# Slot at which the first two layers gather their per-tile condition and LoRA rows

A Trainium2 kernel in Tile, reviewed for correctness before it was run.

## The reference

~~~python
import numpy as np
import jax
import jax.numpy as jnp
def _softmax(x, axis=-1):
    return jax.nn.softmax(x, axis=axis)
def _gelu(x):
    return jax.nn.gelu(x, approximate=True)
def _silu(x):
    return jax.nn.silu(x)
def _sigmoid(x):
    return jax.nn.sigmoid(x)
def _layernorm(x, axis=-1, eps=1e-05):
    m = jnp.mean(x, axis=axis, keepdims=True)
    v = jnp.var(x, axis=axis, keepdims=True)
    return (x - m) / jnp.sqrt(v + eps)
def _scatter_add(tgt, idx, src, axis=0):
    return tgt.at[idx].add(src)
def _segment_sum(src, seg, n):
    return jax.ops.segment_sum(src, seg, n)
kernel_name = 'mk_cond_resid_d4_seqx_r8_33adcc'
def setup_inputs(seed: int=0):
    np.random.seed(seed)
    _w = jnp.asarray
    def _rec_inputs():
        import jax
        import jax.numpy as jnp
        _rk = jax.random.key(seed)
        x = -7.109e-05 + 0.9999 * jax.random.normal(jax.random.fold_in(_rk, 1), (64, 32, 512), jnp.float32)
        _lenS = 32 - jax.random.randint(jax.random.fold_in(_rk, 7), (64,), 0, max(1, 32 // 4) + 1, jnp.int32)
        _lenS2 = 32 - jax.random.randint(jax.random.fold_in(_rk, 8), (64,), 0, max(1, 32 // 4) + 1, jnp.int32)
        itok_B_0_15 = jax.random.randint(jax.random.fold_in(_rk, 11), (64,), 0, 16, jnp.int32)
        itok_B_6_15 = jax.random.randint(jax.random.fold_in(_rk, 12), (64,), 6, 16, jnp.int32)
        itok_Bx16_0_63 = jax.random.randint(jax.random.fold_in(_rk, 13), (64, 16), 0, 64, jnp.int32)
        itok_B_207_1644 = jax.random.randint(jax.random.fold_in(_rk, 14), (64,), 207, 1645, jnp.int32)
        return (x, itok_B_0_15, itok_B_6_15, itok_Bx16_0_63, itok_B_207_1644)
    x, itok_B_0_15, itok_B_6_15, itok_Bx16_0_63, itok_B_207_1644 = _rec_inputs()
    def _L0_cond_setup():
        import jax, jax.numpy as jnp
        import numpy as np
        B, C, T = (64, 32, 512)
        S, D = (16, 32)
        key = jax.random.key(seed)
        k1, k2, k3 = jax.random.split(key, 3)
        x = jax.random.normal(k1, (B, C, T), dtype=jnp.float32)
        condition = jax.random.randint(k2, (B,), 0, S, dtype=jnp.int64)
        bound = float(np.sqrt(6.0 / C))
        weights = jax.random.uniform(k3, (S, C, D), dtype=jnp.float32, minval=-bound, maxval=bound)
        return {'x': x, 'condition': condition, 'weights': weights}
    _L0_cond_all = _L0_cond_setup()
    _L0_cond_in = {k: v for k, v in _L0_cond_all.items() if k in ('weights',)}
    del _L0_cond_all
    def _L1_cond_setup():
        import jax, jax.numpy as jnp
        import numpy as np
        B, S, D_IN, D_OUT = (4, 256, 512, 512)
        RANK, MAX_LORAS = (16, 32)
        key = jax.random.key(seed)
        ks = jax.random.split(key, 6)
        x = jax.random.normal(ks[0], (B, S, D_IN), dtype=jnp.float32)
        adapter_ids = jax.random.randint(ks[1], (B,), 0, MAX_LORAS)
        base_weight = jax.random.normal(ks[2], (D_OUT, D_IN), dtype=jnp.float32) * D_IN ** (-0.5)
        base_bias = jax.random.normal(ks[3], (D_OUT,), dtype=jnp.float32) * 0.01
        lora_A_w = jax.random.normal(ks[4], (MAX_LORAS, RANK, D_IN), dtype=jnp.float32) * D_IN ** (-0.5)
        lora_B_w = jax.random.normal(ks[5], (MAX_LORAS, D_OUT, RANK), dtype=jnp.float32) * RANK ** (-0.5)
        return {'x': x, 'adapter_ids': adapter_ids, 'base_weight': base_weight, 'base_bias': base_bias, 'lora_A_w': lora_A_w, 'lora_B_w': lora_B_w}
    _L1_cond_all = _L1_cond_setup()
    _L1_cond_in = {k: v for k, v in _L1_cond_all.items() if k in ('base_weight', 'base_bias', 'lora_A_w', 'lora_B_w')}
    del _L1_cond_all
    def _L2_cond_setup():
        import jax, jax.numpy as jnp
        import numpy as np
        B, S, HID = (4, 128, 512)
        D, HQ, HK = (128, 32, 8)
        PAGES, PSIZE, NPP = (64, 32, 16)
        THETA = 10000.0
        EPS = 1e-06
        SCALE = 1.0 / float(np.sqrt(D))
        def _rmsnorm(t, w):
            var = jnp.mean(t * t, axis=-1, keepdims=True)
            return t * jax.lax.rsqrt(var + EPS) * w
        def _rope(t, pos):
            inv_freq = 1.0 / THETA ** (jnp.arange(0, D, 2, dtype=jnp.float32) / D)
            freqs = pos[..., None].astype(jnp.float32) * inv_freq
            cos = jnp.cos(freqs)[:, :, None, :]
            sin = jnp.sin(freqs)[:, :, None, :]
            t1, t2 = (t[..., :D // 2], t[..., D // 2:])
            return jnp.concatenate([t1 * cos - t2 * sin, t2 * cos + t1 * sin], axis=-1)
        key = jax.random.key(seed)
        ks = jax.random.split(key, 10)
        x = jax.random.normal(ks[0], (B, S, HID), jnp.float32)
        Wq = jax.random.normal(ks[1], (HQ * D, HID), jnp.float32) * 0.02
        Wk = jax.random.normal(ks[2], (HK * D, HID), jnp.float32) * 0.02
        Wv = jax.random.normal(ks[3], (HK * D, HID), jnp.float32) * 0.02
        Wo = jax.random.normal(ks[4], (HID, HQ * D), jnp.float32) * 0.02
        q_norm_w = jax.random.uniform(ks[5], (D,), jnp.float32)
        k_norm_w = jax.random.uniform(ks[6], (D,), jnp.float32)
        k_cache = jax.random.normal(ks[7], (PAGES, PSIZE, HK, D), jnp.float32)
        v_cache = jax.random.normal(ks[8], (PAGES, PSIZE, HK, D), jnp.float32)
        block_table = jnp.arange(B * NPP, dtype=jnp.int32).reshape(B, NPP)
        cache_seqlens = jax.random.randint(ks[9], (B,), 0, 475).astype(jnp.int32)
        return dict(x=x, Wq=Wq, Wk=Wk, Wv=Wv, Wo=Wo, q_norm_w=q_norm_w, k_norm_w=k_norm_w, k_cache=k_cache, v_cache=v_cache, block_table=block_table, cache_seqlens=cache_seqlens)
    _L2_cond_all = _L2_cond_setup()
    _L2_cond_in = {k: v for k, v in _L2_cond_all.items() if k in ('Wq', 'Wk', 'Wv', 'Wo', 'q_norm_w', 'k_norm_w', 'k_cache', 'v_cache')}
    del _L2_cond_all
    def _L3_cond_setup():
        import jax, jax.numpy as jnp
        import numpy as np
        NUM_CONDITIONS = 16
        IN_CH = 32
        OUT_CH = 32
        B = 64
        T = 512
        key = jax.random.key(seed)
        k_x, k_w, k_c = jax.random.split(key, 3)
        x = jax.random.normal(k_x, (B, IN_CH, T), dtype=jnp.float32)
        bound = float(np.sqrt(6.0 / IN_CH))
        weights = jax.random.uniform(k_w, (NUM_CONDITIONS, IN_CH, OUT_CH), dtype=jnp.float32, minval=-bound, maxval=bound)
        condition = jax.random.randint(k_c, (B,), 0, NUM_CONDITIONS, dtype=jnp.int64)
        return {'x': x, 'weights': weights, 'condition': condition}
    _L3_cond_all = _L3_cond_setup()
    _L3_cond_in = {k: v for k, v in _L3_cond_all.items() if k in ('weights',)}
    del _L3_cond_all
    return {'x': x, 'itok_B_0_15': itok_B_0_15, 'itok_B_6_15': itok_B_6_15, 'itok_Bx16_0_63': itok_Bx16_0_63, 'itok_B_207_1644': itok_B_207_1644, 'L0_cond_weights': _L0_cond_in['weights'], 'L1_cond_base_weight': _L1_cond_in['base_weight'], 'L1_cond_base_bias': _L1_cond_in['base_bias'], 'L1_cond_lora_A_w': _L1_cond_in['lora_A_w'], 'L1_cond_lora_B_w': _L1_cond_in['lora_B_w'], 'L2_cond_Wq': _L2_cond_in['Wq'], 'L2_cond_Wk': _L2_cond_in['Wk'], 'L2_cond_Wv': _L2_cond_in['Wv'], 'L2_cond_Wo': _L2_cond_in['Wo'], 'L2_cond_q_norm_w': _L2_cond_in['q_norm_w'], 'L2_cond_k_norm_w': _L2_cond_in['k_norm_w'], 'L2_cond_k_cache': _L2_cond_in['k_cache'], 'L2_cond_v_cache': _L2_cond_in['v_cache'], 'L3_cond_weights': _L3_cond_in['weights']}
def reference(x, itok_B_0_15, itok_B_6_15, itok_Bx16_0_63, itok_B_207_1644, L0_cond_weights, L1_cond_base_weight, L1_cond_base_bias, L1_cond_lora_A_w, L1_cond_lora_B_w, L2_cond_Wq, L2_cond_Wk, L2_cond_Wv, L2_cond_Wo, L2_cond_q_norm_w, L2_cond_k_norm_w, L2_cond_k_cache, L2_cond_v_cache, L3_cond_weights):
    import jax
    import jax.numpy as jnp
    def _L0_cond_ref(x, condition, weights):
        import jax, jax.numpy as jnp
        import numpy as np
        B, C, T = (64, 32, 512)
        S, D = (16, 32)
        W = weights[condition]
        return jnp.einsum('bct,bcd->bdt', x, W)
    def _L1_cond_ref(x, adapter_ids, base_weight, base_bias, lora_A_w, lora_B_w):
        import jax, jax.numpy as jnp
        import numpy as np
        B, S, D_IN, D_OUT = (4, 256, 512, 512)
        RANK, MAX_LORAS = (16, 32)
        result = jnp.einsum('bsd,od->bso', x, base_weight) + base_bias
        A = lora_A_w[adapter_ids]
        Bw = lora_B_w[adapter_ids]
        h = jnp.einsum('bsd,brd->bsr', x, A)
        lora_out = jnp.einsum('bsr,bor->bso', h, Bw)
        result = result + lora_out
        return result.astype(x.dtype)
    def _L2_cond_ref(x, Wq, Wk, Wv, Wo, q_norm_w, k_norm_w, k_cache, v_cache, block_table, cache_seqlens):
        import jax, jax.numpy as jnp
        import numpy as np
        B, S, HID = (4, 128, 512)
        D, HQ, HK = (128, 32, 8)
        PAGES, PSIZE, NPP = (64, 32, 16)
        THETA = 10000.0
        EPS = 1e-06
        SCALE = 1.0 / float(np.sqrt(D))
        def _rmsnorm(t, w):
            var = jnp.mean(t * t, axis=-1, keepdims=True)
            return t * jax.lax.rsqrt(var + EPS) * w
        def _rope(t, pos):
            inv_freq = 1.0 / THETA ** (jnp.arange(0, D, 2, dtype=jnp.float32) / D)
            freqs = pos[..., None].astype(jnp.float32) * inv_freq
            cos = jnp.cos(freqs)[:, :, None, :]
            sin = jnp.sin(freqs)[:, :, None, :]
            t1, t2 = (t[..., :D // 2], t[..., D // 2:])
            return jnp.concatenate([t1 * cos - t2 * sin, t2 * cos + t1 * sin], axis=-1)
        bsz, seqlen, _ = x.shape
        q = jnp.einsum('bsd,ed->bse', x, Wq).reshape(bsz, seqlen, HQ, D)
        k = jnp.einsum('bsd,ed->bse', x, Wk).reshape(bsz, seqlen, HK, D)
        v = jnp.einsum('bsd,ed->bse', x, Wv).reshape(bsz, seqlen, HK, D)
        q = _rmsnorm(q, q_norm_w)
        k = _rmsnorm(k, k_norm_w)
        pos = cache_seqlens[:, None] + jnp.arange(seqlen)[None, :]
        q = _rope(q, pos)
        k = _rope(k, pos)
        L = NPP * PSIZE
        kc = k_cache[block_table].reshape(bsz, L, HK, D)
        vc = v_cache[block_table].reshape(bsz, L, HK, D)
        k_all = jnp.concatenate([kc, k], axis=1)
        v_all = jnp.concatenate([vc, v], axis=1)
        valid_c = jnp.arange(L)[None, :] < cache_seqlens[:, None]
        valid = jnp.concatenate([valid_c, jnp.ones((bsz, seqlen), dtype=bool)], axis=1)
        rep = HQ // HK
        k_all = jnp.repeat(k_all, rep, axis=2)
        v_all = jnp.repeat(v_all, rep, axis=2)
        scores = jnp.einsum('bqhd,bkhd->bhqk', q, k_all) * SCALE
        scores = jnp.where(valid[:, None, None, :], scores, -1e+30)
        probs = jax.nn.softmax(scores, axis=-1)
        o = jnp.einsum('bhqk,bkhd->bqhd', probs, v_all)
        o = o.reshape(bsz, seqlen, HQ * D)
        return jnp.einsum('bse,de->bsd', o, Wo)
    def _L3_cond_ref(x, weights, condition):
        import jax, jax.numpy as jnp
        import numpy as np
        NUM_CONDITIONS = 16
        IN_CH = 32
        OUT_CH = 32
        B = 64
        T = 512
        W = weights[condition]
        return jnp.einsum('bct,bcd->bdt', x, W)
    x = x + _L0_cond_ref(x, itok_B_0_15, L0_cond_weights)
    x = x + _L1_cond_ref(x, itok_B_6_15, L1_cond_base_weight, L1_cond_base_bias, L1_cond_lora_A_w, L1_cond_lora_B_w)
    x = x + _L2_cond_ref(x, L2_cond_Wq, L2_cond_Wk, L2_cond_Wv, L2_cond_Wo, L2_cond_q_norm_w, L2_cond_k_norm_w, L2_cond_k_cache, L2_cond_v_cache, itok_Bx16_0_63, itok_B_207_1644)
    x = x + _L3_cond_ref(x, L3_cond_weights, itok_B_0_15)
    return x
_drawn_inputs = setup_inputs
def setup_inputs(seed=0):
    import zlib
    import numpy as np
    out = dict(_drawn_inputs(seed))
    spreads = {}
    factors = {'L1_cond_base_bias': 8.0,
     'L2_cond_Wq': 4.15,
     'L2_cond_Wk': 8.0,
     'L2_cond_Wv': 8.0,
     'L2_cond_q_norm_w': 7.211,
     'L2_cond_k_norm_w': 8.0,
     'L2_cond_k_cache': 4.24}
    for name, (base, spread) in spreads.items():
        noise = np.random.default_rng([zlib.crc32(name.encode()), seed]).standard_normal(out[name].shape)
        drawn = base * np.exp(spread * noise) if base else spread * noise
        out[name] = jnp.asarray(drawn.astype(out[name].dtype))
    for name, factor in factors.items():
        out[name] = (out[name] * factor).astype(out[name].dtype)
    return out
~~~

## The kernel before

This version gave wrong values:

~~~text
output 0 (64, 32, 512): relative error 1.087e+00 (under 2e-2 is asked for); farthest at (31, 4, 432): -30.07704734802246 for 41.12711715698242
~~~

Parts that the change does not touch are left out, as marked.

~~~python
import math
from contextlib import ExitStack
import numpy as np
import concourse.bass as bass
import concourse.tile as tile
from concourse import mybir
from concourse._compat import with_exitstack
from concourse.masks import make_identity
F32 = mybir.dt.float32
I32 = mybir.dt.int32
AF = mybir.ActivationFunctionType
ALU = mybir.AluOpType
AX = mybir.AxisListType
PSUM = bass.MemoryType.PSUM
DRAM = bass.MemoryType.DRAM
SP = mybir.EngineType.SP
ENGINES = {
    mybir.EngineType.PE,
    mybir.EngineType.DVE,
    mybir.EngineType.Activation,
    mybir.EngineType.Pool,
    SP,
}
P = 128
B, S, HID = 64, 32, 512
NT = B * S // P
NB = P // S
NC = HID // P
D = 128
HK, REP = 8, 4
NPAIR = HK // 2
NG = 2
KG = HK // NG
L = 512
LA = L + S
PAGES, PSIZE = 64, 32
NPP = L // PSIZE
RANK = 16
THETA = 10000.0
EPS = 1e-6
SCALE = 1.0 / math.sqrt(D)
ROOT = math.sqrt(D)
BIG = 1e30
CUT = 9 * PSIZE
TWO_PI = 2.0 * math.pi
TWO_PI_HI = 6.28125
TWO_PI_LO = TWO_PI - TWO_PI_HI
PI_BELOW = 3.1415925
ROUND = 12582912.0
I_COND, I_ADAPT, I_POS, I_SEQ, I_TABLE = 0, NT, 2 * NT, 3 * NT, 3 * NT + B
N_INT = I_TABLE + B * NC
# ... lines 52 to 71 left out
):
# ... lines 73 to 82 left out
    const = ctx.enter_context(tc.tile_pool(name="const", bufs=1))
    dram = ctx.enter_context(tc.tile_pool(name="dram", bufs=1, space=DRAM))
    wpool = ctx.enter_context(tc.tile_pool(name="weights", bufs=1))
    small = ctx.enter_context(tc.tile_pool(name="small", bufs=4))
    ints_sb = const.tile([P, N_INT], I32, name="ints_sb")
    nc.sync.dma_start(out=ints_sb, in_=ints)
    ident = const.tile([P, P], F32, name="ident")
    make_identity(nc, ident)
    same = const.tile([P, P], F32, name="same")
# ... lines 92 to 94 left out
    lane = const.tile([P, 1], I32, name="lane")
    nc.gpsimd.iota(lane, pattern=[[0, 1]], base=0, channel_multiplier=1)
    def lanes(name, n):
        i = const.tile([P, 1], I32, name=f"{name}_i")
        f = const.tile([P, 1], F32, name=f"{name}_f")
# ... lines 100 to 103 left out
    def rows_of(pool, name, source, n, size, lanes, times=1.0, first=0.0, tag=None):
        i = pool.tile([P, n], I32, name=name, tag=tag or name)
        for c in range(0, n, 64):
            m = min(n - c, 64)
            f = small.tile([P, 64], F32, name=f"{name}_f", tag="rows_f", bufs=2)
# ... lines 109 to 117 left out
    minus_half = const.tile([P, 1], F32, name="minus_half")
    nc.gpsimd.memset(minus_half, -0.5)
    seq_f = const.tile([P, B], F32, name="seq_f")
    key_f = const.tile([P, LA], F32, name="key_f")
    def channel_diagonal(pool, table, t):
        rows = pool.tile([P, S], F32, name="mix_rows", bufs=2)
        gather(rows, table, cond_rows[:, t : t + 1])
        diag = pool.tile([P, NB, S], F32, name="mix_diag", bufs=4)
# ... lines 126 to 133 left out
    def load_kv_weights(g, kind):
        w = wpool.tile([P, NC, KG * D], F32, name=f"w{'kv'[kind]}{g}", tag=f"w{kind}")
# ... lines 136 to 141 left out
    def load_q_weights(g, k):
        w_sb["q", k] = wpool.tile([P, NC, REP * D], F32, name=f"wq{g}_{k}", tag=f"w{2 + k}")
        nc.sync.dma_start(out=w_sb["q", k], in_=wq[KG * g + k])
    def load_o_weights(k):
        tag = f"w{(1, 0, 2, 3, 4, 5, 6, 7)[k]}"
        w_sb["o", k] = wpool.tile([P, REP, HID], F32, name=f"wo{k}", tag=tag)
        nc.sync.dma_start(out=w_sb["o", k], in_=wo[k])
    x_dram = [dram.tile([P, HID], F32, name=f"x_{t}") for t in range(NT)]
    xT_dram = [dram.tile([P, NC, P], F32, name=f"xT_{t}") for t in range(NT)]
    xS_dram = [dram.tile([P, 2, NC, P], F32, name=f"xS_{p}") for p in range(NT // 2)]
    rot_dram = [dram.tile([P, 4, D], F32, name=f"rot_{t}") for t in range(NT)]
    kT_dram = [dram.tile([PAGES, D, KG * PSIZE], F32, name=f"kT_{g}") for g in range(NG)]
    v_dram = dram.tile([PAGES * PSIZE, KG * D], F32, name="v_1")
    vn_dram = [
        [dram.tile([P, KG * D], F32, name=f"vn_{g}_{t}") for t in range(NT)] for g in range(NG)
    ]
    o_dram = [
        [dram.tile([P, KG * REP, P], F32, name=f"o_{g}_{t}") for t in range(NT)] for g in range(NG)
    ]
    with ExitStack() as l2:
        proj = ExitStack()
        proj_pool = proj.enter_context(tc.tile_pool(name="proj", bufs=1, side="right"))
        first = ExitStack()
        first_pool = first.enter_context(tc.tile_pool(name="first", bufs=1, side="right"))
        start = ExitStack()
        start_pool = start.enter_context(tc.tile_pool(name="start", bufs=1, side="right"))
        front_pool = l2.enter_context(tc.tile_pool(name="front", bufs=1))
        ps_s = l2.enter_context(tc.tile_pool(name="ps_s", bufs=1, space=PSUM))
        ps_t = l2.enter_context(tc.tile_pool(name="ps_t", bufs=1, space=PSUM))
        ps_m = l2.enter_context(tc.tile_pool(name="ps_m", bufs=1, space=PSUM))
        ps_a = first.enter_context(tc.tile_pool(name="ps_a", bufs=1, space=PSUM))
        room = {}
        LAG = 2
        VLAG = LAG + 1
        SLOTS = NB * KG
# ... lines 177 to 179 left out
        class Turn:
            def __init__(self, g, c, pool, bufs):
                self.g, self.c, self.pool, self.bufs = g, c, pool, bufs
                self.first = 2 * g * PAGES * PSIZE + c * P
                self.rows = pool.tile([P, 2, 2 * D], F32, name="page_rows", bufs=bufs[0])
# ... lines 185 to 191 left out
            def turn(self):
                if self.g:
                    self.ps = room["o"].tile([P, HID], F32, name="pageT_ps", tag="o3")
                else:
                    self.ps = ps_s.tile([P, 2 * HID], F32, name="s_ps")
# ... lines 197 to 202 left out
            def keep(self):
                self.turned = self.pool.tile(
# ... lines 205 to 221 left out
        def angles():
            for name, src, scale in (("q", q_norm, -SCALE * ROOT), ("k", k_norm, ROOT)):
                raw = start_pool.tile([P, 2, D // 2], F32, name=f"{name}_raw")
                nc.sync.dma_start(out=raw.rearrange("p a b -> p (a b)"), in_=across(src, D))
                for what in ("cos", "sin"):
                    norm_w[name, what] = start_pool.tile(
# ... lines 228 to 233 left out
            freq = start_pool.tile([P, D // 2], F32, name="freq")
            nc.sync.dma_start(out=freq, in_=across(inv_freq, D // 2))
            pos = start_pool.tile([P, NT], F32, name="pos")
# ... lines 237 to 240 left out
            trig = w_sb["trig"] = wpool.tile([P, 2, NT, D // 2], F32, name="trig", tag="w8")
            first_two = wpool.tile([P, 2, NT, D // 2], F32, name="angles", tag="w6")
            last_two = wpool.tile([P, 2, n], F32, name="rests", tag="w7")
# ... lines 244 to 259 left out
            def sine(i):
                nc.vector.tensor_scalar(clipped, rest, PI_BELOW, -PI_BELOW, ALU.min, ALU.max)
                nc.scalar.activation(trig[:, i].rearrange("p t f -> p (t f)"), clipped, AF.Sin)
            yield
# ... lines 264 to 279 left out
        def rotary(t):
            rot = start_pool.tile([P, 4, D], F32, name="rot", bufs=2)
# ... lines 282 to 295 left out
        class First:
            def __init__(self, t):
                self.t = t
                self.x = first_pool.tile([P, HID], F32, name="x_sb", bufs=5)
                nc.sync.dma_start(out=self.x, in_=x[t * P : (t + 1) * P, :])
            def fetch(self):
                self.rows = first_pool.tile([P, S], F32, name="mix_rows", bufs=2)
                gather(self.rows, w0, cond_rows[:, self.t : self.t + 1])
                if self.t % 2 == 0:
                    at = slice(self.t // 2, self.t // 2 + 1)
                    lora["a"] = first_pool.tile([P, HID], F32, name="a_rows")
                    gather(lora["a"], lora_a, lora["rows"][:, at])
                    lora["b"] = first_pool.tile([P, HID], F32, name="b_rows", bufs=2)
                    gather(lora["b"], lora_b, lora["rows"][:, at])
                self.b_rows = lora["b"]
            def diagonal(self):
                self.diag = first_pool.tile([P, NB, S], F32, name="mix_diag", bufs=2)
# ... lines 313 to 318 left out
            def mix(self):
                self.ps = ps_a.tile([P, HID], F32, name="mix_ps", tag="mix")
# ... lines 321 to 331 left out
            def turn(self, src, name, tag):
                self.ps_of_turn = ps_a.tile([P, NC, P], F32, name=f"{name}_ps", tag=tag)
# ... lines 334 to 339 left out
            def keep_a(self):
                lora["aT"] = first_pool.tile([P, NC, P], F32, name="aT")
# ... lines 342 to 344 left out
            def keep_x(self):
                self.xT = first_pool.tile([P, NC, P], F32, name="x1T", bufs=2)
                nc.scalar.copy(self.xT, self.ps_of_turn)
            def ranks(self):
                self.h = ps_a.tile([P, P], F32, name="h_ps", tag="tx")
# ... lines 350 to 357 left out
            def own_ranks(self):
                self.hT = first_pool.tile([P, P], F32, name="hT", bufs=2)
                nc.vector.tensor_tensor(self.hT, self.h, lora["mask"][self.t % 2], ALU.mult)
            def linear(self, chunks):
                if chunks[0] == 0:
                    self.ps = ps_a.tile([P, HID], F32, name="l1_ps", tag="l")
# ... lines 364 to 373 left out
            def keep_out(self):
                p, i = divmod(self.t, 2)
                pool = first_pool if p else proj_pool
                name = "ab"[i]
                self.x2T = pool.tile([P, NC, P], F32, name=f"x_{name}")
# ... lines 379 to 381 left out
            def sums(self):
                p = self.t // 2
                pool = first_pool if p else proj_pool
                a, b = first_of[self.t - 1].x2T, self.x2T
                s = pool.tile([P, NC, P], F32, name="x_12")
                nc.vector.tensor_tensor(s[:, lo], b[:, lo], b[:, hi], ALU.add)
                nc.vector.tensor_tensor(s[:, hi], s[:, lo], a[:, lo], ALU.subtract)
                r = pool.tile([P, NC, P], F32, name="x_34")
# ... lines 390 to 407 left out
        class Pair:
# ... lines 409 to 418 left out
            def load(self, name):
# ... lines 420 to 425 left out
                self.x[name] = proj_pool.tile([P, NC, P], F32, name=f"x_{name}")
                nc.sync.dma_start(out=self.x[name], in_=src)
            def load_rotary(self):
                for i, step in enumerate(self.steps):
                    step.rot = proj_pool.tile([P, 4, D], F32, name=f"rot_{i}")
                    nc.sync.dma_start(out=step.rot, in_=rot_dram[step.t])
        class Plain:
# ... lines 433 to 435 left out
            def project(self, c):
                if c == 0:
                    self.ps = ps_m.tile([P, HID], F32, name="proj_ps", tag="m")
# ... lines 439 to 445 left out
            def take_values(self):
                self.v = proj_pool.tile([P, KG * D], F32, name="v_rows")
# ... lines 448 to 450 left out
            def take_keys(self, norm):
                norm.raw = proj_pool.tile([P, REP, D], F32, name="raw", bufs=6)
                nc.scalar.copy(norm.raw, self.ps.rearrange("p (h d) -> p h d", h=REP))
        def block_sum(b, what):
# ... lines 455 to 457 left out
            if what != 3 and w_sb["sum", what] is None:
                w_sb["sum", what] = wpool.tile(
# ... lines 460 to 476 left out
        class Block:
            ORDER = (
# ... lines 479 to 488 left out
            def project(self, i, c):
                x, half, w = self.ORDER[i]
                if c == 0:
                    self.ps = ps_m.tile([P, HID], F32, name="proj_ps", tag="m")
# ... lines 493 to 499 left out
            def new(self):
                return proj_pool.tile([P, REP, D], F32, name="raw", bufs=6)
# ... lines 502 to 527 left out
        class Norm:
            def __init__(self, pair, i, k=None):
                self.i, self.step, self.k = i, pair_of[pair].steps[i], k
            def squares(self):
                self.ss = small.tile([P, REP], F32, name="ss")
                sq = proj_pool.tile([P, REP, D], F32, name="sq", tag="sq", bufs=2)
# ... lines 534 to 537 left out
            def power(self):
                nc.vector.tensor_scalar(self.ss, self.ss, D * EPS, None, ALU.add)
                self.rstd = small.tile([P, REP], F32, name="rstd")
# ... lines 541 to 547 left out
            def straight(self):
                which = 2 if self.k is None else 0
                self.a = proj_pool.tile([P, REP, D], F32, name="rot_a", bufs=2)
# ... lines 551 to 556 left out
            def swapped(self):
                which = 3 if self.k is None else 1
                self.b = proj_pool.tile([P, REP, D], F32, name="rot_b", tag="sq", bufs=2)
# ... lines 560 to 571 left out
            def turn(self):
                if "o" in room:
                    self.tp = room["o"].tile([P, REP, P], F32, name="head_ps", tag="o3")
                else:
                    self.tp = ps_t.tile([P, REP, P], F32, name="head_ps", tag="t")
                for h in range(REP):
                    nc.tensor.transpose(self.tp[:, h, :], self.a[:, h, :], ident)
            def keep(self):
                if self.k is None:
                    dst = front_pool.tile([P, NB, KG, S], F32, name="kT_new", bufs=3)
                    self.step.kT_new = dst
                else:
                    dst = front_pool.tile(
# ... lines 585 to 591 left out
        class Unit:
            def __init__(self, u):
# ... lines 594 to 598 left out
                self.kT = room["kT"].tile([P, NPP + 1, KG, PSIZE], F32, name="kT")
# ... lines 600 to 614 left out
            def fetch_values(self):
                at = slice(self.b * NC + len(self.v), self.b * NC + len(self.v) + 1)
                v = room["v"].tile([P, KG * D], F32, name="v_sb", bufs=8)
# ... lines 618 to 624 left out
            def mask(self):
                self.pen = room["attn"].tile([P, LA], F32, name="pen")
# ... lines 627 to 629 left out
            def fetch_new(self):
                self.v_new = room["v"].tile([P, D], F32, name="v_new", bufs=3)
# ... lines 632 to 637 left out
            def begin(self):
# ... lines 639 to 642 left out
                self.new = room["attn"].tile([P, KG, S], F32, name="p_new")
                self.sm, self.total, self.pT, self.o_ps = {}, {}, {}, {}
            def scores(self, k):
                q = step_of[self.s].qT[k][:, self.j].rearrange("p h s -> p (h s)")
                ps = ps_s.tile([P, 2 * HID], F32, name="s_ps")
# ... lines 648 to 655 left out
                sm = self.sm[k] = room["attn"].tile([P, LA], F32, name="sm", bufs=3)
                top = small.tile([P, 1], F32, name="top")
# ... lines 658 to 663 left out
                    op0=ALU.add,
                    op1=ALU.min,
                    accum_out=top,
                )
                total = self.total[k] = small.tile([P, 1], F32, name="total")
                nc.scalar.activation(sm, sm, AF.Exp, bias=top, scale=-1.0, accum_out=total)
            def divide(self, k):
                sm = self.sm[k]
                share = small.tile([P, 1], F32, name="share")
                nc.vector.reciprocal(share, self.total[k])
                nc.scalar.activation(sm[:, :L], sm[:, :L], AF.Copy, scale=share)
                nc.vector.tensor_scalar(self.new[:, k, :], sm[:, L:], share, None, ALU.mult)
            def flip_new(self):
                if last_scores:
                    ps = last_scores.pop()[:, :P]
                else:
                    ps = ps_s.tile([P, 2 * HID], F32, name="s_ps")[:, :P]
                nc.tensor.transpose(ps, self.new.rearrange("p k s -> p (k s)"), ident)
                self.pT_new = room["attn"].tile([P, P], F32, name="pT_new")
                nc.scalar.copy(self.pT_new, ps)
            def flip(self, k):
                ps = ps_t.tile([P, NC, P], F32, name="pT_ps", tag="t")
                for c in range(NC):
                    nc.tensor.transpose(ps[:, c, :], self.sm[k][:, c * P : (c + 1) * P], ident)
                pT = self.pT[k] = room["attn"].tile([P, NC, P], F32, name="pT")
                nc.vector.tensor_copy(pT, ps)
            def values(self, k):
                if k == 0:
                    self.o_three = room["o"].tile([P, KG - 1, HID], F32, name="o_ps", tag="o")
                    self.o_ps = {i: self.o_three[:, i, :P] for i in range(KG - 1)}
                elif k == KG - 1:
                    self.o_ps[k] = room["o"].tile([P, HID], F32, name="o_ps3", tag="o3")[:, :P]
                for c in range(NC):
                    nc.tensor.matmul(
                        self.o_ps[k],
                        lhsT=self.v[c][:, k * D : (k + 1) * D],
                        rhs=self.pT[k][:, c, :],
                        start=(c == 0),
                        stop=False,
                    )
            def values_new(self):
                for k in range(KG):
                    rows_k = slice(k * S, (k + 1) * S)
                    nc.tensor.matmul(
                        self.o_ps[k],
                        lhsT=self.v_new[rows_k, :],
                        rhs=self.pT_new[rows_k, :],
                        start=False,
                        stop=True,
                    )
            def finish(self):
                if self.j == 0:
                    oT_of[self.s] = room["attn"].tile([P, KG * REP, P], F32, name="oT", bufs=1)
                dst = oT_of[self.s].rearrange("p (k h) s -> p k h s", k=KG)[
                    :, :, :, self.j * S : (self.j + 1) * S
                ]
                nc.scalar.copy(
                    dst[:, KG - 1], self.o_ps[KG - 1].rearrange("p (h s) -> p h s", h=REP)
                )
                nc.scalar.copy(
                    dst[:, : KG - 1],
                    self.o_three[:, :, :P].rearrange("p k (h s) -> p k h s", h=REP),
                )
            def store(self):
                nc.sync.dma_start(out=o_dram[self.g][self.t], in_=oT_of.pop(self.s))
        plan = {}
        def at(slot, where, do, *args):
            plan.setdefault((slot, where), []).append((do, args))
        def run(slot, where):
            for do, args in plan.pop((slot, where), ()):
                do(*args)
        step_of, pair_of, unit_of, turn_of, first_of = {}, {}, {}, {}, {}
        oT_of, rot_of, rows = {}, {}, {}
        pieces = []
        busy = {}
        turning = set()
        def norm_piece(slot):
            if not pieces or pieces[0][0] > slot or busy.get(slot, 0) >= 2:
                return
            busy[slot] = busy.get(slot, 0) + 1
            _, piece, norm = pieces.pop(0)
            piece()
            if norm:
                slot += 1
                while slot in turning or (slot - VLAG) % KG == KG - 1:
                    slot += 1
                turning.add(slot)
                at(slot, "turn", norm.turn)
                at(slot, "keep", norm.keep)
        def begin_norm(slot, norm):
            at(slot, "act", norm.squares)
            at(slot + 1, "power", norm.power)
            for piece in (norm.scale, norm.straight, norm.swapped, norm.sum):
                pieces.append((slot + 2, piece, norm if piece == norm.sum else None))
        def begin_plain(pair, i, kind, slots):
            part = Plain(pair, i, kind)
            for c, slot in enumerate(slots):
                at(slot, "pe", part.project, c)
            last = slots[-1]
            if kind:
                at(last, "act", part.take_values)
                at(last, "store", part.store_values)
            else:
                norm = Norm(pair, i)
                at(last, "act", part.take_keys, norm)
                at(last, "pe", begin_norm, last, norm)
        def begin_block(pair, b, slots):
            block = Block(pair, b)
            for i in range(7):
                for c in (0, 1):
                    at(slots[2 * i + c], "pe", block.project, i, c)
                last = slots[2 * i + 1]
                norm = None
                if i in (1, 4, 5, 6):
                    norm = Norm(pair, i // 5, 2 * b + (i in (4, 5)))
                    at(last, "pe", begin_norm, last, norm)
                at(last, "act" if i == 0 else "dve", block.take, i, norm)
                busy[last] = busy.get(last, 0) + (0, 1, 1, 1, 1, 2, 1)[i]
        def call(table, key, name, *args):
            getattr(table[key], name)(*args)
        def make(table, key, what, *args, **kw):
            table[key] = what(*args, **kw)
        WINDOW = 2 * SLOTS
        AHEAD = 1
        n_pairs = len(steps) // 2
        for i in range(n_pairs):
            home = WINDOW * (i - 1) - AHEAD
            g, p = divmod(i, NT // 2)
            if i == 0:
                at(home - 11, "fetch", make, pair_of, 0, Pair, 0)
            for w, name in ((23, "a"), (27, "12"), (30, "34"), (31, "b")):
                if i + 1 < n_pairs:
                    if name == "a":
                        at(home + w, "store", make, pair_of, i + 1, Pair, i + 1)
                    at(home + w, "store", call, pair_of, i + 1, "load", name)
            at(home + 6, "fetch", call, pair_of, i, "load_rotary")
            w = home
            for kind, j, slots in (
                (1, 0, (0, 0, 1, 2)),
                (1, 1, (3, 3, 4, 5)),
                (0, 0, (6, 6, 7, 8)),
                (0, 1, (9, 9, 10, 10)),
            ):
                slots = [home + w for w in slots]
                at(slots[0], "fetch", begin_plain, i, j, kind, slots)
            for b, slots in enumerate(
                (
                    (11, 11, 12, 13, 14, 14, 15, 16, 17, 17, 18, 19, 20, 20),
                    (21, 22, 23, 23, 24, 25, 26, 26, 27, 28, 29, 29, 30, 31),
                )
            ):
                slots = [home + w for w in slots]
                at(slots[0], "fetch", begin_block, i, b, slots)
            if p == 0:
                sums = [(b, what) for b in (0, 1) for what in (3, 2, 1)] + [(0, 4), (1, 4)]
                for w, one in enumerate(sums):
                    at(home + 4 + w, "dve", block_sum, *one)
            if p == NT // 2 - 1:
                last = g == NG - 1
                if last:
                    loads = [(load_o_weights, k) for k in range(2 * KG)]
                else:
                    loads = [(load_kv_weights, g + 1, k) for k in (1, 0)]
                    loads += [(load_q_weights, g + 1, k) for k in range(KG)]
                for w, load in zip((6, 11, 21, 21, 32, 32, 32, 32), loads):
                    at(home + w, "fetch", *load)
        n = KG * len(units)
        begin = -WINDOW - AHEAD - 11
        ready = -6
        for t in range(NT):
            home = -WINDOW - AHEAD - 7 + 2 * t
            f = [first_of, t]
            at(max(begin, home - 5), "fetch", make, *f, First, t)
            at(max(begin, home - 5), "pool", call, *f, "fetch")
            at(home - 2, "dve", call, *f, "diagonal")
            at(home - 1, "pe", call, *f, "mix")
            at(home - 1, "dve", call, *f, "add")
            if t % 2 == 0:
                at(home - 1, "turn", call, *f, "turn_a")
                at(home - 1, "keep", call, *f, "keep_a")
            at(home, "turn", call, *f, "turn_x")
            at(home, "keep", call, *f, "keep_x")
            at(home + 1, "pool", call, *f, "bias")
            at(home + 1, "pe", call, *f, "ranks")
            at(home + 1, "dve", call, *f, "own_ranks")
            at(home + 2, "pe", call, *f, "linear", (0, 1, 2))
            at(home + 3, "pe", call, *f, "linear", (3, 4))
            at(home + 3, "dve", call, *f, "add")
            at(home + 4, "store", call, *f, "store_x")
            at(home + 4, "turn", call, *f, "turn_out")
            at(home + 4, "keep", call, *f, "keep_out")
            at(home + 5, "store", call, *f, "store")
            if t % 2:
                at(home + 5, "dve", call, *f, "sums")
                at(home + 6, "store", call, *f, "store_sums")
            home = SLOTS * t + 9
            turning.add(home)
            at(home - 6, "fetch", lambda t: make(turn_of, t, Turn, 1, t, room["pages"], (1, 1)), t)
            at(home, "turn", call, turn_of, t, "turn")
            at(home, "keep", call, turn_of, t, "keep")
            at(home + 1, "store", call, turn_of, t, "store")
        for c in range(NT):
            home = -27 + c
            key = -1 - c
            at(home - 3 if c > 3 else begin + 2, "fetch", make, turn_of, key, Turn, 0, c, start_pool, (4, 2))
            at(home, "turn", call, turn_of, key, "turn")
            at(home, "keep", call, turn_of, key, "keep")
            at(home + 1, "store", call, turn_of, key, "store")
            at(begin + 11 + c // 2, "dve", rotary, c)
            at(begin + 11 + c // 2, "store", store_rotary, c)
        for u in range(len(units)):
            at(KG * (u - 1) if u else ready, "fetch", make, unit_of, u, Unit, u)
            at(KG * (u - 1) + 1 if u else -1, "pool", call, unit_of, u, "mask")
            for c in range(NC):
                at(KG * u - 1 + c, "pool", call, unit_of, u, "fetch_values")
            at(KG * u - 1, "fetch", call, unit_of, u, "fetch_new")
            at(KG * u - 2, "act", call, unit_of, u, "begin")
        def second_rows():
            rows["v"] = rows_of(const, "v_rows", table, B * NC, PSIZE, lane32_f, tag="rows_0")
        at(n // 2 - 2, "dve", second_rows)
        early = {}
        o_pools = []
        def fetch_o(name, g, t):
            o = o_pools[0].tile([P, KG * REP, P], F32, name="o_in", tag=name)
            nc.sync.dma_start(out=o, in_=o_dram[g][t])
            early[name] = o
        def third_weights(k):
            dst = w_sb["o", k][:, :, HID // 2 :]
            nc.vector.tensor_tensor(dst, w_sb["o", KG + k][:, :, HID // 2 :], dst, ALU.subtract)
        def early_sums(i):
            a11, a12, a21, a22 = (early[f"a{i}"] for i in (11, 12, 21, 22))
            if i == 0:
                early["s3"] = wpool.tile([P, KG * REP, P], F32, name="s3", tag="w8")
            dst, a, op, b = (
                (early["s3"], a11, ALU.subtract, a21),
                (a21, a21, ALU.add, a22),
                (a11, a21, ALU.subtract, a11),
                (a12, a12, ALU.subtract, a11),
            )[i]
            nc.vector.tensor_tensor(dst, a, b, op)
        def early_product(name, o, first, half, i):
            if i == 0:
                early[name] = ps_m.tile([P, HID], F32, name="proj_ps", tag="m")[:, : HID // 2]
            nc.tensor.matmul(
                early[name],
                lhsT=early[o][:, i, :],
                rhs=w_sb["o", first + i // REP][:, i % REP, half * HID // 2 : (half + 1) * HID // 2],
                start=(i == 0),
                stop=(i == KG * REP - 1),
            )
        def early_keep(name):
            ps = early[name]
            early[name] = o_pools[0].tile([P, HID // 2], F32, name=f"{name}_first")
            nc.scalar.copy(early[name], ps)
        home = n - 24
        for j, (name, o, k, half) in enumerate(
            (("p1", "a11", 0, 0), ("p2", "a12", KG, 0), ("p7", "s3", 0, 1))
        ):
            for i in range(KG * REP):
                at(home + 8 * j + i // 2, "pe", early_product, name, o, k, half, i)
            at(home + 8 * j + 7, "act", early_keep, name)
        for k in range(KG):
            at(home + 8 + k, "dve", third_weights, k)
        for i, w in enumerate((5, 13, 15, 17)):
            at(home + w, "dve", early_sums, i)
        def slot(i):
            run(i, "fetch")
            run(i, "pool")
            new, k = None, i % KG
            if 0 <= i < n:
                new = unit_of[i // KG]
                new.scores(k)
            if LAG <= i < n + LAG:
                turned = unit_of[(i - LAG) // KG]
                turned.flip((i - LAG) % KG)
            run(i, "pe")
            run(i, "power")
            norm_piece(i)
            if LAG <= i < n + LAG and (i - LAG) % KG == KG - 1:
                turned.flip_new()
            run(i, "turn")
            if i >= VLAG:
                old = unit_of[(i - VLAG) // KG]
                old.values((i - VLAG) % KG)
                if (i - VLAG) % KG == KG - 1:
                    old.values_new()
                    at(i, "act", old.finish)
                    if old.j == NB - 1:
                        at(i + 1, "store", old.store)
            if new:
                new.divide(k)
            run(i, "dve")
            norm_piece(i)
            norm_piece(i)
            run(i, "keep")
            run(i, "act")
            run(i, "store")
        with tc.manual_schedule(engines=ENGINES):
            adapt_sb = first_pool.tile([P, NT // 2], I32, name="adapt_sb")
            for i in (0, 1):
                nc.sync.dma_start(
                    out=adapt_sb[i * P // 2 : (i + 1) * P // 2, :],
                    in_=bass.AP(
                        tensor=ints.tensor,
                        offset=ints.offset + I_ADAPT + i,
                        ap=[[2 * N_INT, P // 2], [2, NT // 2]],
                    ),
                )
            lora["rows"] = rows_of(first_pool, "lora_rows", adapt_sb, NT // 2, RANK, lane16_f)
            slot(begin)
            lora["base"] = first_pool.tile([P, NC, HID], F32, name="base_sb")
            nc.sync.dma_start(out=lora["base"], in_=base_w)
            lora["bias"] = first_pool.tile([P, HID], F32, name="bias_sb")
            nc.sync.dma_start(out=lora["bias"], in_=across(base_b, HID))
            lora["mask"] = []
            for i in (0, 1):
                mask_i = first_pool.tile([P, P], I32, name=f"mask_i{i}")
                nc.gpsimd.iota(
                    mask_i, pattern=[[-RANK, NB], [0, S]], base=-i * P // 2, channel_multiplier=1
                )
                low = small.tile([P, P], F32, name="mask_low", bufs=1)
                mask = first_pool.tile([P, P], F32, name=f"lora_mask{i}")
                nc.vector.tensor_scalar(low, mask_i, 0.0, None, ALU.is_ge)
                nc.vector.tensor_scalar(mask, mask_i, float(RANK), None, ALU.is_lt)
                nc.vector.tensor_tensor(mask, mask, low, ALU.mult)
                lora["mask"].append(mask)
            more = angles()
            next(more)
            load_kv_weights(0, 1)
            load_kv_weights(0, 0)
            for i in range(begin + 1, begin + 11):
                slot(i)
                for _ in range(2 if i < begin + 6 else 1):
                    next(more, None)
                if i == begin + 1:
                    for k in range(KG):
                        load_q_weights(0, k)
                if i == begin + 5:
                    nc.vector.tensor_copy(seq_f, ints_sb[:, I_SEQ : I_SEQ + B])
                    key_i = start_pool.tile([P, LA], I32, name="key_i")
                    nc.gpsimd.iota(key_i, pattern=[[1, LA]], base=0, channel_multiplier=0)
                    nc.vector.tensor_copy(key_f, key_i)
                    nc.vector.memset(key_f[:, L:], -BIG)
                    for k in (0, 1):
                        base = 2.0 * k * PAGES * PSIZE + 1
                        rows["pair", k] = rows_of(
                            const, f"pair_rows_{k}", table, B * NC, PSIZE, lane32_f, 2.0, base,
# ... lines 1011 to 1013 left out
            for i in range(begin + 11, n + VLAG):
                if i == ready - 1:
                    start.close()
                    room["kT"] = l2.enter_context(tc.tile_pool(name="kT", bufs=2))
                if i == -2:
                    first.close()
                    pages = ExitStack()
                    room["pages"] = pages.enter_context(
                        tc.tile_pool(name="pages", bufs=1, side="right")
                    )
                    room["v"] = l2.enter_context(tc.tile_pool(name="v", bufs=2))
                    room["attn"] = l2.enter_context(tc.tile_pool(name="attn", bufs=2))
                    room["o"] = l2.enter_context(tc.tile_pool(name="ps_o", bufs=1, space=PSUM))
                if i == SLOTS * NT + 8:
                    pages.close()
                if i == n - 27:
                    assert not pieces
                    proj.close()
                    o_pools.append(
                        ctx.enter_context(tc.tile_pool(name="o_first", bufs=1, side="right"))
# ... lines 1034 to 1041 left out
    with ExitStack() as l3:
        sums = l3.enter_context(tc.tile_pool(name="sums", bufs=1))
        pool = l3.enter_context(tc.tile_pool(name="out", bufs=1))
        psum = l3.enter_context(tc.tile_pool(name="out_ps", bufs=2, space=PSUM))
        HALF = HID // 2
# ... lines 1047 to 1049 left out
        def new_block(name):
            w = sums.tile([P, KG, REP, HALF], F32, name=name)
# ... lines 1052 to 1055 left out
        def product(o, w):
            ps = psum.tile([P, HID], F32, name="out_ps", tag="p", bufs=6)
# ... lines 1058 to 1070 left out
        def mixed(t, x3, diag):
            ps = psum.tile([P, HID], F32, name="mix_ps")
# ... lines 1073 to 1075 left out
            y = pool.tile([P, HID], F32, name="y", bufs=2)
            add(y, ps, x3)
            nc.sync.dma_start(out=out[t * P : (t + 1) * P, :], in_=y)
        with tc.manual_schedule(engines=ENGINES):
            waiting = []
            for pair in range(NT // 2):
                t = 2 * pair
                names = ("a11", "a12", "a21", "a22")
                if pair:
                    a11, a12, a21, a22 = [
                        (pool if pair % 2 and name < "a2" else o_pools[0]).tile(
# ... lines 1087 to 1092 left out
                    s3 = wpool.tile([P, KG * REP, P], F32, name="s3", tag="w8")
                else:
                    a11, a12, a21, a22 = [early[name] for name in names]
                x3 = [pool.tile([P, HID], F32, name="x3", bufs=4) for _ in (0, 1)]
                for i in (0, 1):
                    nc.sync.dma_start(out=x3[i], in_=x_dram[t + i])
                if pair:
                    p_1 = product(a11, w11)
                    p1 = pool.tile([P, HALF], F32, name="p1")
# ... lines 1102 to 1121 left out
                p17 = pool.tile([P, HALF], F32, name="p17")
# ... lines 1123 to 1131 left out
                add(x3[0][:, hi], p_5, x3[0][:, hi])
                diag = [channel_diagonal(pool, w3, t + i) for i in (0, 1)]
                p_4 = product(a22, w_4)
                add(x3[1][:, lo], p_4, x3[1][:, lo])
# ... lines 1136 to 1158 left out
):
# ... lines 1160 to 1202 left out
    args = [
        nc.dram_tensor(k, v.shape, mybir.dt.from_np(v.dtype), kind="ExternalInput").ap()
        for k, v in arrays.items()
    ]
    args.append(nc.dram_tensor("out", (B * S, HID), F32, kind="ExternalOutput").ap())
# ... lines 1208 to 1212 left out
~~~

## The change

The first stage runs 16 token tiles through the conditioned channel mix and the LoRA linear layer on a two-slot cadence, ahead of attention. Each tile's condition rows, and for every second tile the A and B adapter rows, are gathered by indirect DMA on the Pool queue a few slots before use. The change places that gather four slots before the tile's home slot, and the load of x stays at five. The next pair's rows should arrive in time with single-buffered A rows and double-buffered B rows.

~~~diff
--- before.py
+++ after.py
@@ -833,9 +833,9 @@
         for t in range(NT):
             home = -WINDOW - AHEAD - 7 + 2 * t
             f = [first_of, t]
             at(max(begin, home - 5), "fetch", make, *f, First, t)
-            at(max(begin, home - 5), "pool", call, *f, "fetch")
+            at(max(begin, home - 4), "pool", call, *f, "fetch")
             at(home - 2, "dve", call, *f, "diagonal")
             at(home - 1, "pe", call, *f, "mix")
             at(home - 1, "dve", call, *f, "add")
             if t % 2 == 0:
~~~

## The check

The check is the build for the chip, then a run in the instruction-level simulator with its race detector on. The run must end, and the outputs must be finite and agree with the reference within bounds. The ways it can end:

A. it passes
B. a data race: two accesses to the same memory (SBUF, PSUM or DRAM) that nothing orders, a PSUM bank conflict among them
C. a semaphore race: a wait that different increments can meet, or an increment or clear that is not ordered with a wait and can change what the wait sees
D. deadlock or hang: instructions wait on each other for ever, whether the build finds the cycle, the simulator stops, or the run times out
E. NaN or inf turns up in an output or on the way
F. wrong values: finite, but they differ from the reference by more than the check allows
G. a read of memory that was never written or still holds another tile's data, or an access out of bounds
H. the build refuses the kernel: no space, an operand or instruction that the hardware rules do not allow, or a check of the builder such as low-precision accumulation
I. the chip stops the program with an error

## The review, before the run

**Slot numbers.** `WINDOW` = 32 and `AHEAD` = 1, so `begin` = -44 and home(t) = -40 + 2t. Inside `slot(i)` the order is fetch, pool, scores, pe, turn, dve, keep, act, store.

**A rows: what the move touches.** `lora["a"]` is one Python entry shared by all tiles, and `first_pool.tile([P, HID], F32, name="a_rows")` has one buffer. The entry is replaced in `fetch` of each even t. `turn_a`, whose body is not shown, evidently reads it at home(t)-1 in the turn stage.
- Before: fetch(t+2) ran at home(t+2)-5 = home(t)-1 in the pool stage, ahead of turn in the same slot. Tile 0's `turn_a` at -41 therefore transposed the A rows gathered for tiles 2 and 3.
- Every pair but the last used the next pair's adapters. The values were finite and nothing raced, which fits the reported error of about 1. Attention is sharp, so a wrong LoRA term changes which keys win.
- After: fetch(t+2) runs at home(t), one slot after `turn_a`. Tile 2's gather is at -40 and `turn_a(0)` is at -41. The binding is right, and the one-buffer reuse waits only on PE transposes already issued.

**B rows.** Each tile captures `self.b_rows = lora["b"]` in its own fetch. fetch(1) at -42 comes before fetch(2) at -40, so tile 1 keeps its pair's B. With `bufs=2`, fetch(4) at -36 needs the buffer that tile 1's `linear (3, 4)` reads at -35. Pool thus waits for a PE instruction of the next slot. That matmul needs `hT` (DVE, slot -37) and earlier PE work, and nothing queued on Pool behind the gather. Before the change this gather was at -37, further ahead, and the build and run completed. No cycle.

**`aT`.** There is one buffer. It is written at home(t)-1 in keep and read by `ranks` of t at home(t)+1 and of t+1 at home(t)+3 in pe. The next `keep_a` is at home(t)+3 in keep, after pe. Safe.

**`mix_rows`.** `bufs=2`; gathered at home-4 and read by `diagonal` at home-2 in dve. Two slots remain, and semaphores cover the latency. Safe.

**Pool order.** Before, bias(t-3) and fetch(t) shared a slot, with bias inserted first. Now bias(t-3) is at home(t)-5 and fetch(t) at home(t)-4, so their order is unchanged. A few set-up instructions, such as the `key_i` iota after slot -39, now come before fetch(3). They are independent of it.

**Edges.** Tile 0 still gathers at max(-44, -44), after `lora["rows"]` is built. Tile 1 gathers at -42. The last tile gathers at -14, and `first.close()` is at -2. Every slot from -44 on is run, so no planned call is lost.

**PSUM.** ps_s takes 2 banks, and ps_t and ps_m one each, which leaves 4 for ps_a and later for `o` plus `o3`. The change does not affect this. `ps_of_turn` is set and consumed in one slot for each of a, x and out.

**LoRA indexing.** `adapt_sb` reads row 2q for partition q of each half, so batch q//16 matches 16 rank rows per batch. The masks select partitions 0-63 for even tiles and 64-127 for odd. Correct.

**Other shared state.** `rows["v"]` is built at slot 254 in dve, after group 0's last value gather in that slot's pool stage and before the first of group 1 at 255. The early output products read `w_sb["o", 0]`'s upper half for p7 from home+16, after `third_weights` at home+8 to +11. Both hold.

**Least trust.** The shared `lora` dictionary and the unseen bodies of `turn_a` and `ranks`. A second, independent value fault in the left-out lines could hide behind the first. The A-row fault alone explains the size and spread of the error, including a worst element in tile 7.

A 0.86, B 0.01, C 0.005, D 0.02, E 0.005, F 0.08, G 0.01, H 0.005, I 0.005

Forecast: A

## The result

The version passed the check. It also gave the right result on a Trainium2 chip.

## Why

**What the two runs decide.** The two versions differ in one line: the gather moves from `home - 5` to `home - 4`. The earlier one ended with finite wrong values, relative error 1.087. The later one passes and is right on a chip. The gather's slot is therefore the cause.

**The A rows.** `fetch` on an even tile stores its tile in a shared entry, `lora["a"] = first_pool.tile([P, HID], F32, name="a_rows")`. The planner holds only the call `turn_a`, so the entry is looked up when the slot runs. With `home = -40 + 2t`:

- Before: tile t+2's `fetch` ran at home(t+2)-5 = home(t)-1, the slot of `turn_a` for tile t. `run(i, "pool")` stands ahead of `run(i, "turn")`, so the entry had already been replaced. At slot -41, tile 0's turn took the rows gathered for tiles 2 and 3.
- After: that `fetch` runs at home(t), one slot later. Tile 2's gather is at -40 and tile 0's turn at -41.

The last pair has no successor, so seven of the eight pairs were affected before. The farthest element, batch 31, is row 996 and lies in tile 7, inside an affected pair. Every access was ordered, only to the wrong tile, which fits wrong values without a race.

**Why the other rows were not the cause.** The mix rows are kept per tile in `self.rows`. The B rows are kept by `self.b_rows = lora["b"]`, and tile t+1's `fetch` stands before tile t+2's in both versions. If `linear` read `lora["b"]` at home(t)+3 instead, the new version would be wrong as well, since the next pair's gather is at home(t) for even t and at home(t)-2 for odd t. The pass speaks against that.

**One buffer for A.** The new gather comes in code order after the transposes of the old rows. It waits on work already issued to the tensor engine.

**Two buffers for B.** Tile 4's gather at -36 needs the buffer of the first pair, last used by tile 1's `linear` with chunks `(3, 4)` at -35. The waiter stands before the holder here. The holder needs `own_ranks` of tile 1 at -37 and tensor-engine work queued ahead of it, none of which needs a later Pool instruction. Within `fetch`, the mix and A gathers are issued before the B gather, so tile 4's own are not held up by it.

**Transposed A.** `aT` is written in keep at home(t)-1 and read by `ranks` at home(t)+1 and home(t)+3. The next `keep_a` is at home(t)+3 in keep, which follows pe.

**Lead time.** The mix rows are gathered two slots before `diagonal`, the A rows three before `turn_a`. A late arrival would only make the reader wait.

**What would break it.** The margin for A is one slot. Moving `turn_a` to `home` would bring the fault back, because pool precedes turn there too. A second buffer for `a_rows` would not have cured the old version, since the name was replaced, not the bytes. Neither was run.

**Not settled.** The bodies of `turn_a`, `ranks` and `linear` are left out. That `turn_a` reads the shared entry is inferred from the window between the two gather slots. That `ranks` reads `aT`, and that the last chunk of `linear` reads the B rows, is inferred from names and shapes. No run isolates the A rows.

## On a chip

This version also gave the right result on a Trainium2 chip, so nothing is open for that run. The Trainium skill's page "PSUM — Partial Sum Buffer" says that the PSUM written-bits that an earlier kernel left on the core persist within a runtime process. In the printed code `start=(c == 0)` and `start=(i == 0)` open the groups afresh, while other groups lie in left-out lines.

## The review in hindsight

The forecast was right. The deciding step is "Tile 2's gather is at -40 and `turn_a(0)` is at -41. The binding is right", reached by computing home(t) and using the order of stages inside `slot`. The review first explained the earlier failure by the same count, so it could tell that this edit removes the cause and does not merely shift it.

It also worked out the B buffer's forward wait, the one wait on later code among the buffers that the moved gather fills, and used the fact that the earlier version had built and run to its end with the same wait.

One remark goes beyond the evidence: "Attention is sharp, so a wrong LoRA term changes which keys win" was not checked. The forecast does not rest on it. The doubt about a second value fault in left-out lines was fair and is now closed for the inputs checked.

## What to carry to other kernels

When planned calls read a shared Python entry at the time they run, count the slot of every replacement against the slot of the last read, and compare stages when both fall in one slot. The framework orders accesses to the tile it is given. It cannot know that the name already points to the next tile, so such a fault can appear, as here, as finite wrong values and not as a race. When a gather moves, recount every buffer it fills, including those with a reader that stands later in code than the next write.
